# Software-pipelining the source-row split, transpose and xT copy one tile ahead in the softmax loop, and reordering the Vector work inside the segment-sum passes

A Trainium2 kernel in raw Bass, reviewed for correctness before it was run.

## The reference

~~~python
import numpy as np
import jax
import jax.numpy as jnp
def _softmax(x, axis=-1):
    return jax.nn.softmax(x, axis=axis)
def _gelu(x):
    return jax.nn.gelu(x, approximate=True)
def _silu(x):
    return jax.nn.silu(x)
def _sigmoid(x):
    return jax.nn.sigmoid(x)
def _layernorm(x, axis=-1, eps=1e-05):
    m = jnp.mean(x, axis=axis, keepdims=True)
    v = jnp.var(x, axis=axis, keepdims=True)
    return (x - m) / jnp.sqrt(v + eps)
def _scatter_add(tgt, idx, src, axis=0):
    return tgt.at[idx].add(src)
def _segment_sum(src, seg, n):
    return jax.ops.segment_sum(src, seg, n)
kernel_name = 'mk_gnn_resnorm_d4_gnn_r64_e3e996'
def setup_inputs(seed: int=0):
    np.random.seed(seed)
    _w = jnp.asarray
    def _rec_inputs():
        import jax
        import jax.numpy as jnp
        _gk = jax.random.key(seed)
        x = -0.0004402 + 1 * jax.random.normal(jax.random.fold_in(_gk, 1), (100000, 16), jnp.float32)
        src = jax.random.randint(jax.random.fold_in(_gk, 2), (50000,), 0, 100000, jnp.int32)
        dst = jnp.minimum((100000 * jax.random.uniform(jax.random.fold_in(_gk, 3), (50000,)) ** 2.0).astype(jnp.int32), 99999)
        _o = jnp.argsort(dst, stable=True)
        src = src[_o]
        dst = dst[_o]
        edge_attr_16 = -3.57403e-05 + 0.999761 * jax.random.normal(jax.random.fold_in(_gk, 12), (50000, 16), jnp.float32)
        edge_type_8 = jax.random.randint(jax.random.fold_in(_gk, 14), (50000,), 0, 8, jnp.int32)
        return (x, src, dst, edge_attr_16, edge_type_8)
    x, src, dst, edge_attr_16, edge_type_8 = _rec_inputs()
    def _L0_gnn_setup():
        import jax, jax.numpy as jnp
        import numpy as np
        N_NODES = 30000
        N_EDGES = 300000
        IN_FEATS = 16
        OUT_FEATS = 16
        EDGE_DIM = 16
        key = jax.random.key(seed)
        ks = jax.random.split(key, 8)
        feat = jax.random.normal(ks[0], (N_NODES, IN_FEATS), dtype=jnp.float32)
        efeat = jax.random.normal(ks[1], (N_EDGES, EDGE_DIM), dtype=jnp.float32)
        W_msg = jax.random.normal(ks[2], (EDGE_DIM, IN_FEATS * OUT_FEATS), dtype=jnp.float32) * 0.1
        b_msg = jnp.zeros((IN_FEATS * OUT_FEATS,), dtype=jnp.float32)
        W_attn = jax.random.normal(ks[3], (EDGE_DIM, IN_FEATS * OUT_FEATS), dtype=jnp.float32) * 0.1
        b_attn = jnp.zeros((IN_FEATS * OUT_FEATS,), dtype=jnp.float32)
        src = jax.random.randint(ks[4], (N_EDGES,), 0, N_NODES, dtype=jnp.int32)
        dst = jax.random.randint(ks[5], (N_EDGES,), 0, N_NODES, dtype=jnp.int32)
        return {'feat': feat, 'efeat': efeat, 'W_msg': W_msg, 'b_msg': b_msg, 'W_attn': W_attn, 'b_attn': b_attn, 'src': src, 'dst': dst}
    _L0_gnn_all = _L0_gnn_setup()
    _L0_gnn_in = {k: v for k, v in _L0_gnn_all.items() if k in ('W_msg', 'b_msg', 'W_attn', 'b_attn')}
    del _L0_gnn_all
    def _L1_gnn_setup():
        import jax, jax.numpy as jnp
        import numpy as np
        N_NODES = 50000
        N_EDGES = 12500
        D = 16
        key = jax.random.key(seed)
        k1, k2, k3, k4 = jax.random.split(key, 4)
        x = jax.random.normal(k1, (N_NODES, D), dtype=jnp.float32)
        edge_index = jax.random.randint(k2, (2, N_EDGES), 0, N_NODES, dtype=jnp.int64)
        W_tp = jax.random.normal(k3, (D, D, D), dtype=jnp.float32) * (1.0 / D)
        weight = jax.random.normal(k4, (D, D), dtype=jnp.float32) * 0.01
        bias = jnp.zeros((D,), dtype=jnp.float32)
        return {'x': x, 'edge_index': edge_index, 'W_tp': W_tp, 'weight': weight, 'bias': bias}
    _L1_gnn_all = _L1_gnn_setup()
    _L1_gnn_in = {k: v for k, v in _L1_gnn_all.items() if k in ('W_tp', 'weight', 'bias')}
    del _L1_gnn_all
    def _L2_gnn_setup():
        import jax, jax.numpy as jnp
        import numpy as np
        N_NODES = 3125
        N_EDGES = 50000
        F_IN = 16
        N_CLASSES = 16
        def _gin_conv(x, src, dst, eps, wa, ba, wb, bb, n_nodes):
            agg = jax.ops.segment_sum(x[src], dst, num_segments=n_nodes)
            h = (1.0 + eps) * x + agg
            h = jax.nn.relu(h @ wa + ba) @ wb + bb
            return h
        key = jax.random.key(seed)
        ks = jax.random.split(key, 8)
        s = 1.0 / np.sqrt(F_IN)
        return {'x': jax.random.normal(ks[0], (N_NODES, F_IN), dtype=jnp.float32), 'edge_index': jax.random.randint(ks[1], (2, N_EDGES), 0, N_NODES, dtype=jnp.int32), 'eps1': jnp.zeros((), dtype=jnp.float32), 'w1a': jax.random.normal(ks[2], (F_IN, 16), dtype=jnp.float32) * s, 'b1a': jnp.zeros((16,), dtype=jnp.float32), 'w1b': jax.random.normal(ks[3], (16, 16), dtype=jnp.float32) * 0.25, 'b1b': jnp.zeros((16,), dtype=jnp.float32), 'eps2': jnp.zeros((), dtype=jnp.float32), 'w2a': jax.random.normal(ks[4], (16, N_CLASSES), dtype=jnp.float32) * 0.25, 'b2a': jnp.zeros((N_CLASSES,), dtype=jnp.float32), 'w2b': jax.random.normal(ks[5], (N_CLASSES, N_CLASSES), dtype=jnp.float32) * 0.25, 'b2b': jnp.zeros((N_CLASSES,), dtype=jnp.float32)}
    _L2_gnn_all = _L2_gnn_setup()
    _L2_gnn_in = {k: v for k, v in _L2_gnn_all.items() if k in ('eps1', 'w1a', 'b1a', 'w1b', 'b1b', 'eps2', 'w2a', 'b2a', 'w2b', 'b2b')}
    del _L2_gnn_all
    def _L3_gnn_setup():
        import jax, jax.numpy as jnp
        import numpy as np
        N_NODES = 100000
        N_EDGES = 15625
        MSG_DIM = 16
        HID_DIM = 16
        N_EDGE_TYPE = 8
        key = jax.random.key(seed)
        ks = jax.random.split(key, 9)
        features = jax.random.normal(ks[0], (N_NODES, HID_DIM), dtype=jnp.float32)
        edge_src = jax.random.randint(ks[1], (N_EDGES,), 0, N_NODES, dtype=jnp.int32)
        edge_dst = jax.random.randint(ks[2], (N_EDGES,), 0, N_NODES, dtype=jnp.int32)
        edge_type = jax.random.randint(ks[3], (N_EDGES,), 0, N_EDGE_TYPE, dtype=jnp.int32)
        edge_emb = jax.random.normal(ks[4], (N_EDGE_TYPE, MSG_DIM * HID_DIM), dtype=jnp.float32) * 0.1
        s = 1.0 / np.sqrt(HID_DIM)
        w_ih = jax.random.uniform(ks[5], (3 * HID_DIM, MSG_DIM), minval=-s, maxval=s, dtype=jnp.float32)
        w_hh = jax.random.uniform(ks[6], (3 * HID_DIM, HID_DIM), minval=-s, maxval=s, dtype=jnp.float32)
        b_ih = jax.random.uniform(ks[7], (3 * HID_DIM,), minval=-s, maxval=s, dtype=jnp.float32)
        b_hh = jax.random.uniform(ks[8], (3 * HID_DIM,), minval=-s, maxval=s, dtype=jnp.float32)
        return {'features': features, 'edge_src': edge_src, 'edge_dst': edge_dst, 'edge_type': edge_type, 'edge_emb': edge_emb, 'w_ih': w_ih, 'w_hh': w_hh, 'b_ih': b_ih, 'b_hh': b_hh}
    _L3_gnn_all = _L3_gnn_setup()
    _L3_gnn_in = {k: v for k, v in _L3_gnn_all.items() if k in ('edge_emb', 'w_ih', 'w_hh', 'b_ih', 'b_hh')}
    del _L3_gnn_all
    return {'x': x, 'src': src, 'dst': dst, 'edge_attr_16': edge_attr_16, 'edge_type_8': edge_type_8, 'L0_gnn_W_msg': _L0_gnn_in['W_msg'], 'L0_gnn_b_msg': _L0_gnn_in['b_msg'], 'L0_gnn_W_attn': _L0_gnn_in['W_attn'], 'L0_gnn_b_attn': _L0_gnn_in['b_attn'], 'L1_gnn_W_tp': _L1_gnn_in['W_tp'], 'L1_gnn_weight': _L1_gnn_in['weight'], 'L1_gnn_bias': _L1_gnn_in['bias'], 'L2_gnn_eps1': _L2_gnn_in['eps1'], 'L2_gnn_w1a': _L2_gnn_in['w1a'], 'L2_gnn_b1a': _L2_gnn_in['b1a'], 'L2_gnn_w1b': _L2_gnn_in['w1b'], 'L2_gnn_b1b': _L2_gnn_in['b1b'], 'L2_gnn_eps2': _L2_gnn_in['eps2'], 'L2_gnn_w2a': _L2_gnn_in['w2a'], 'L2_gnn_b2a': _L2_gnn_in['b2a'], 'L2_gnn_w2b': _L2_gnn_in['w2b'], 'L2_gnn_b2b': _L2_gnn_in['b2b'], 'L3_gnn_edge_emb': _L3_gnn_in['edge_emb'], 'L3_gnn_w_ih': _L3_gnn_in['w_ih'], 'L3_gnn_w_hh': _L3_gnn_in['w_hh'], 'L3_gnn_b_ih': _L3_gnn_in['b_ih'], 'L3_gnn_b_hh': _L3_gnn_in['b_hh']}
def reference(x, src, dst, edge_attr_16, edge_type_8, L0_gnn_W_msg, L0_gnn_b_msg, L0_gnn_W_attn, L0_gnn_b_attn, L1_gnn_W_tp, L1_gnn_weight, L1_gnn_bias, L2_gnn_eps1, L2_gnn_w1a, L2_gnn_b1a, L2_gnn_w1b, L2_gnn_b1b, L2_gnn_eps2, L2_gnn_w2a, L2_gnn_b2a, L2_gnn_w2b, L2_gnn_b2b, L3_gnn_edge_emb, L3_gnn_w_ih, L3_gnn_w_hh, L3_gnn_b_ih, L3_gnn_b_hh):
    import jax
    import jax.numpy as jnp
    def _L0_gnn_ref(feat, efeat, W_msg, b_msg, W_attn, b_attn, src, dst):
        import jax, jax.numpy as jnp
        import numpy as np
        N_NODES = 30000
        N_EDGES = 300000
        IN_FEATS = 16
        OUT_FEATS = 16
        EDGE_DIM = 16
        N, in_f = feat.shape
        E = efeat.shape[0]
        w_m = (efeat @ W_msg + b_msg).reshape(E, in_f, -1)
        w_a = (efeat @ W_attn + b_attn).reshape(E, in_f, -1)
        h_src = feat[src][:, :, None]
        e1 = w_m * h_src
        e2 = w_a * h_src
        seg_max = jax.ops.segment_max(e2, dst, num_segments=N)
        ex = jnp.exp(e2 - seg_max[dst])
        denom = jax.ops.segment_sum(ex, dst, num_segments=N)
        attn = ex / denom[dst]
        ft = jax.ops.segment_sum(e1 * attn, dst, num_segments=N)
        return ft.sum(axis=1)
    def _L1_gnn_ref(x, edge_index, W_tp, weight, bias):
        import jax, jax.numpy as jnp
        import numpy as np
        N_NODES = 50000
        N_EDGES = 12500
        D = 16
        row, col = (edge_index[0], edge_index[1])
        xr = x[row]
        xc = x[col]
        messages = jnp.einsum('eu,ev,uvw->ew', xr, xc, W_tp)
        out = jnp.zeros((x.shape[0], D), dtype=x.dtype).at[row].add(messages)
        return out @ weight.T + bias
    def _L2_gnn_ref(x, edge_index, eps1, w1a, b1a, w1b, b1b, eps2, w2a, b2a, w2b, b2b):
        import jax, jax.numpy as jnp
        import numpy as np
        N_NODES = 3125
        N_EDGES = 50000
        F_IN = 16
        N_CLASSES = 16
        def _gin_conv(x, src, dst, eps, wa, ba, wb, bb, n_nodes):
            agg = jax.ops.segment_sum(x[src], dst, num_segments=n_nodes)
            h = (1.0 + eps) * x + agg
            h = jax.nn.relu(h @ wa + ba) @ wb + bb
            return h
        src, dst = (edge_index[0], edge_index[1])
        n = x.shape[0]
        h = jax.nn.relu(_gin_conv(x, src, dst, eps1, w1a, b1a, w1b, b1b, n))
        h = _gin_conv(h, src, dst, eps2, w2a, b2a, w2b, b2b, n)
        return jax.nn.log_softmax(h, axis=1)
    def _L3_gnn_ref(features, edge_src, edge_dst, edge_type, edge_emb, w_ih, w_hh, b_ih, b_hh):
        import jax, jax.numpy as jnp
        import numpy as np
        N_NODES = 100000
        N_EDGES = 15625
        MSG_DIM = 16
        HID_DIM = 16
        N_EDGE_TYPE = 8
        n_nodes = features.shape[0]
        A = edge_emb[edge_type].reshape(-1, MSG_DIM, HID_DIM)
        h_src = features[edge_src]
        msg = jnp.einsum('emh,eh->em', A, h_src)
        m = jax.ops.segment_sum(msg, edge_dst, num_segments=n_nodes)
        gi = m @ w_ih.T + b_ih
        gh = features @ w_hh.T + b_hh
        i_r, i_z, i_n = jnp.split(gi, 3, axis=-1)
        h_r, h_z, h_n = jnp.split(gh, 3, axis=-1)
        r = jax.nn.sigmoid(i_r + h_r)
        z = jax.nn.sigmoid(i_z + h_z)
        n = jnp.tanh(i_n + r * h_n)
        h_new = (1.0 - z) * n + z * features
        return h_new
    edge_index = jnp.stack([src, dst])
    x = _layernorm(x + _L0_gnn_ref(x, edge_attr_16, L0_gnn_W_msg, L0_gnn_b_msg, L0_gnn_W_attn, L0_gnn_b_attn, src, dst), axis=-1)
    x = _layernorm(x + _L1_gnn_ref(x, edge_index, L1_gnn_W_tp, L1_gnn_weight, L1_gnn_bias), axis=-1)
    x = _layernorm(x + _L2_gnn_ref(x, edge_index, L2_gnn_eps1, L2_gnn_w1a, L2_gnn_b1a, L2_gnn_w1b, L2_gnn_b1b, L2_gnn_eps2, L2_gnn_w2a, L2_gnn_b2a, L2_gnn_w2b, L2_gnn_b2b), axis=-1)
    x = _layernorm(x + _L3_gnn_ref(x, src, dst, edge_type_8, L3_gnn_edge_emb, L3_gnn_w_ih, L3_gnn_w_hh, L3_gnn_b_ih, L3_gnn_b_hh), axis=-1)
    return x
_drawn_inputs = setup_inputs
def setup_inputs(seed=0):
    import zlib
    import numpy as np
    out = dict(_drawn_inputs(seed))
    spreads = {'L0_gnn_b_msg': (0.0, 0.1),
     'L0_gnn_b_attn': (0.0, 0.547),
     'L1_gnn_bias': (0.0, 0.1),
     'L2_gnn_b1a': (0.0, 0.277),
     'L2_gnn_b1b': (0.0, 0.1),
     'L2_gnn_b2a': (0.0, 0.1),
     'L2_gnn_b2b': (0.0, 0.1)}
    factors = {}
    for name, (base, spread) in spreads.items():
        noise = np.random.default_rng([zlib.crc32(name.encode()), seed]).standard_normal(out[name].shape)
        drawn = base * np.exp(spread * noise) if base else spread * noise
        out[name] = jnp.asarray(drawn.astype(out[name].dtype))
    for name, factor in factors.items():
        out[name] = (out[name] * factor).astype(out[name].dtype)
    return out
~~~

## The kernel before

This version passed the check below.

Parts that the change does not touch are left out, as marked.

~~~python
from contextlib import ExitStack
import concourse.bass as bass
from concourse import mybir
FP32 = mybir.dt.float32
BF16 = mybir.dt.bfloat16
I32 = mybir.dt.int32
U32 = mybir.dt.uint32
ALU = mybir.AluOpType
ACT = mybir.ActivationFunctionType
AX = mybir.AxisListType.X
P = 128
F = 16
N_NODES = 100000
N_EDGES = 50000
TYPES = 8
SLOTS = 56
NODE_TILE = P * SLOTS
NODE_TILES = -(-N_NODES // NODE_TILE)
NP = NODE_TILES * NODE_TILE
PACK = P // F
PACKS = SLOTS // PACK
W = SLOTS * F
ET = 512
TILES = -(-N_EDGES // ET)
EP = TILES * ET
SUB = ET // P
CH = 2
PARTS = 3
GJ = 7
G = GJ * P
GROUPS = EP // G
PASSES = 4
COLS = EP // P
LOOP_FROM, LOOP_TO, DEPTH = 6, TILES - 2, 5
CLEARS = (LOOP_TO - LOOP_FROM) // 2
CLEAR_SLOTS = -(-PASSES * (NP + G) // (CLEARS * P))
CLEAR_ROWS = CLEAR_SLOTS * P
EPS = 1e-5
FAR = -1e30
C_ID, C_TRI, C_BLK, C_TRASH, C_IOTA, C_SELO = 0, 128, 128 + G, 136 + G, 136 + G + GJ, 144 + G + GJ
C_N = C_SELO + F
# ... lines 42 to 44 left out
A_N = 324
def build_program(nc, x, ef, wlog, repcon, src_t, dst_t, next_t, type_t, src_row, dst_row, prev_row,
# ... lines 47 to 49 left out
    with ctx:
        def sb(name, shape, dt=FP32):
            return ctx.enter_context(nc.sbuf_tensor(name, shape, dt))
        def sem(name):
            return ctx.enter_context(nc.semaphore(name))
        def pair(name):
            return [sem(name + "0"), sem(name + "1")]
        def dram(name, shape, dt=FP32):
            return nc.dram_tensor(name, shape, dt).ap()
# ... lines 59 to 147 left out
        ps = [ctx.enter_context(nc.psum_tensor(f"ps{k}", [P, 1024], FP32)) for k in range(4)]
# ... lines 149 to 194 left out
        NODE_HALF = NODE_TILES // 2
# ... lines 196 to 205 left out
        NODE_PHASES = 5
# ... lines 207 to 214 left out
        def _(sp):
# ... lines 216 to 284 left out
            def sum_pass(k, gather_row, key_t, key_row, with_types):
                base = GROUPS * k
                def step(i, c):
                    b = c % 2
                    if later(i, c, 2) or k:
                        wait(y_gathered[b], 2 * i * 8 * GJ + 16 * GJ * (base // 2 + c // 2))
                        wait(sidx_done, base + 2 * i + c - 1)
                    cols = bass.ds((2 * i + c) * GJ, GJ)
                    sp.dma_start(gidx[b][:, :], gather_row[:, cols]).then_inc(sum_in[b], 16)
# ... lines 294 to 301 left out
            for b in range(2):
                wait(ft_scattered[b], 16 * SUB * TILES // 2)
            node_stage(0)
            sum_pass(0, dst_t, src_t, src_row, False)
            wait(added, 16 * GJ * GROUPS)
            node_stage(1)
            sum_pass(1, src_t, dst_t, dst_row, False)
            wait(added, 16 * GJ * GROUPS * 2)
            node_stage(2)
            sum_pass(2, src_t, dst_t, dst_row, False)
            wait(added, 16 * GJ * GROUPS * 3)
            node_stage(3)
            sum_pass(3, src_t, dst_t, dst_row, True)
            wait(added, 16 * GJ * GROUPS * 4)
            node_stage(4)
        @block.gpsimd
        def _(pool):
            pool.iota(kspare[:, :], pattern=[[P, COLS]], base=NP, channel_multiplier=1).then_inc(spare_made, 1)
            def step(i, c):
                if inside(i, c, TILES):
# ... lines 322 to 325 left out
                    pool.tensor_tensor(mfar[:, :, :], mx[c % 2][:, :, 0:ET],
                                       far[c % 2][:, :].unsqueeze(1).broadcast_to((P, CH, ET)),
                                       ALU.add).then_inc(mfar_done, 1)
                gather(i, c + 2)
                if inside(i, c - 5, TILES):
# ... lines 331 to 337 left out
            def gather(i, c):
# ... lines 339 to 342 left out
                if later(i, c, 2):
                    pool.wait_ge(split_done, 5 * (2 * i + c - 1))
                pool.nop(nofuse=True)
                for k in range(SUB):
# ... lines 347 to 353 left out
            def sum_pass(k, table, stage_before):
# ... lines 355 to 357 left out
                def gather(i, c):
                    if not inside(i, c, GROUPS):
                        return
                    b = c % 2
                    pool.wait_ge(sum_in[b], 48 * i + 48 * (base // 2 + c // 2 + 1))
                    if later(i, c, 2) or k:
                        pool.wait_ge(comb_ps, base + 2 * i + c - 1)
                    if k == 3 and later(i, c, 2):
                        pool.wait_ge(zt_done, 2 * i + c - 1)
# ... lines 367 to 371 left out
                def step(i, c):
                    gather(i, c + 2)
                    b = c % 2
                    pool.wait_ge(comb_sb, base + 2 * i + c + 1)
                    pool.wait_ge(sidx_done, base + 2 * i + c + 1)
                    if later(i, c, 1) or k:
                        pool.wait_ge(added, 32 * GJ * i + 16 * GJ * (base + c))
                    pool.nop(nofuse=True)
                    for j in range(GJ):
                        pool.indirect_dma_start(sums_all, bass.IndirectOffsetOnAxis(ap=sidx[b][:, j:j + 1], axis=0),
                                                cmb[b][:, j, :], None, compute_op=ALU.add).then_inc(added, 16)
                gather(0, 0)
                gather(0, 1)
                if k == 0:
                    pool.wait_ge(sums_zero, 16 * CLEARS)
                group_steps(pool, step)
            sum_pass(0, x1_t, 0)
            sum_pass(1, x2_t, 1)
            sum_pass(2, h_t, 2)
            sum_pass(3, x3_t, 3)
        @block.scalar
        def _(act):
            def step(i, c):
                b = c % 2
                if inside(i, c, TILES):
                    act.wait_ge(xT_ps, 2 * i + c + 1)
                    if later(i, c, 1):
                        act.wait_ge(h_ps, 2 * i + c)
                    act.activation(xT[:, :], ps[3][0:PARTS * F, 0:ET], ACT.Copy).then_inc(xT_sb, 1)
                    act.wait_ge(h_ps, 2 * i + c + 1)
                    if later(i, c, 1):
                        act.wait_ge(e1_done, 2 * i + c)
                    act.activation(flat(hS), ps[2][:, :], ACT.Copy).then_inc(h_sb, 1)
                if inside(i, c - 4, TILES):
                    act.wait_ge(ft_ps, 2 * i + c - 4 + 1)
                    if later(i, c - 4, 2):
                        act.wait_ge(ft_scattered[b], 16 * SUB * nth(i, c - 4))
                    act.activation(fts[b][:, :], ps[3][:, 512:512 + SUB * F], ACT.Copy).then_inc(ft_sb, 1)
                if inside(i, c - 2, TILES):
                    act.wait_ge(den_done, 2 * i + c - 2 + 1)
                    if later(i, c - 2, 1):
                        act.wait_ge(inv_done, 2 * i + c - 2)
                    act.activation(lnd[:, :, :], den[b][:, :, :], ACT.Ln).then_inc(ln_done, 1)
                    act.wait_ge(ln_done, 2 * i + c - 2 + 1)
                    if later(i, c - 2, 1):
                        act.wait_ge(rat_done, 2 * i + c - 2)
                    act.activation(inv[:, :, :], lnd[:, :, :], ACT.Exp, scale=-1.0).then_inc(inv_done, 1)
                if inside(i, c, TILES):
                    act.wait_ge(u_done, 2 * i + c + 1)
                    act.activation(uu[b][:, :, :], uu[b][:, :, :], ACT.Exp).then_inc(p_done, 1)
                    act.wait_ge(d_done, 2 * i + c + 1)
                    act.activation(dd[b][:, :, :], dd[b][:, :, :], ACT.Exp).then_inc(c_done, 1)
            softmax_steps(act, step)
            def norm(ph, i, c):
                n = node_count(ph, i, c)
                act.wait_ge(s_xm, n + 1)
                act.activation(sq[:, :], xm[:, :], ACT.Square).then_inc(s_sq, 1)
                act.wait_ge(s_ve, n + 1)
                act.activation(st[:, 3, :], st[:, 2, :], ACT.Sqrt).then_inc(s_sd, 1)
            def both(eng, body):
                with eng.Fori(0, NODE_HALF) as i:
                    body(i, 0)
                    body(i, 1)
            def sum_pass(k):
                base = GROUPS * k
                def step(i, c):
                    b = c % 2
                    n = 2 * i + c
                    if k == 3:
                        act.wait_ge(ztT_ps, n + 1)
                        if later(i, c, 2):
                            act.wait_ge(ym_ps, n - 1)
                        act.activation(ztT[b], ps[0][:, 0:W], ACT.Copy).then_inc(ztT_sb, 1)
                        act.wait_ge(ym_ps, n + 1)
                        if later(i, c, 2):
                            act.wait_ge(comb_ps, base + n - 1)
                        act.activation(ym[b], ps[1][:, 0:GJ * F], ACT.Copy).then_inc(ym_sb, 1)
                    act.wait_ge(comb_ps, base + n + 1)
                    if later(i, c, 2) or k:
                        act.wait_ge(added, 32 * GJ * i + 16 * GJ * (base + c - 1))
                    act.activation(cmb[b][:, :, :].rearrange("p a b -> p (a b)"),
                                   ps[3][:, 512 * b:512 * b + GJ * F], ACT.Copy).then_inc(comb_sb, 1)
                group_steps(act, step)
            both(act, lambda i, c: norm(0, i, c))
            sum_pass(0)
            def bilinear(i, c):
                for g in range(PACKS):
# ... lines 459 to 461 left out
                    act.activation(sT[n_par(c, g)], ps[0][:, 512 * n_par(c, g):512 * n_par(c, g) + P],
                                   ACT.Copy).then_inc(b_tsb, 1)
                norm(1, i, c)
            both(act, bilinear)
            sum_pass(1)
            def gin(q, i, c):
                n = NODE_TILES * q + 2 * i + c
                act.wait_ge(g_tps, n + 1)
                act.activation(yT, ps[0][:, 0:W], ACT.Copy).then_inc(g_tsb, 1)
                act.wait_ge(g_hps, n + 1)
                act.activation(hT, ps[1][:, 0:W], ACT.Relu, bias=prm[:, A_B1A + q:A_B1A + q + 1]).then_inc(g_hsb, 1)
# ... lines 473 to 484 left out
            def gru(i, c):
                n = 2 * i + c
                act.wait_ge(u_tps, n + 1)
                act.activation(mT, ps[0][:, 0:W], ACT.Copy).then_inc(u_tsb, 1)
                act.activation(yT, ps[1][:, 0:W], ACT.Copy).then_inc(u_tsb, 1)
                act.wait_ge(u_g, PACKS * (n + 1))
                act.activation(gates[0], gates[0], ACT.Sigmoid).then_inc(u_sig, 1)
                act.activation(gates[1], gates[1], ACT.Sigmoid).then_inc(u_sig, 1)
                act.wait_ge(u_in, n + 1)
                act.activation(nn, gates[2], ACT.Tanh).then_inc(u_n, 1)
                norm(4 - 1, i, c)
            both(act, gru)
        @block.tensor
        def _(pe):
            pe.wait_ge(cst_in, 80)
            pe.wait_ge(casts, 2)
            for u in range(F):
                last = pe.matmul(ps[0][:, u * F:(u + 1) * F], prm16[:, F + u * P:F + (u + 1) * P], prm16[:, 0:F],
                                 start=True, stop=True)
            last.then_inc(w_tp, 1)
            def step(i, c):
                b = c % 2
                n = 2 * i + c
                if inside(i, c, TILES):
                    pe.wait_ge(split_done, 5 * (n + 1))
                    if later(i, c, 1):
                        pe.wait_ge(xT_sb, n)
                    for k in range(SUB):
                        last = pe.matmul(ps[3][0:PARTS * F, k * P:(k + 1) * P],
                                         xp[:, k, :, :].rearrange("p a f -> p (a f)"), identb[:, :],
                                         start=True, stop=True)
                    last.then_inc(xT_ps, 1)
                if inside(i, c - 4, TILES):
                    pe.wait_ge(rat_done, n - 3)
                    if later(i, c - 4, 1):
                        pe.wait_ge(ft_sb, n - 4)
                    for k in range(SUB):
                        for h in range(CH):
                            last = pe.matmul(ps[3][:, 512 + k * F:512 + (k + 1) * F],
                                             rat[b][:, h, k * P:(k + 1) * P], selo, start=h == 0, stop=h == CH - 1)
                    last.then_inc(ft_ps, 1)
                if inside(i, c, TILES):
                    pe.wait_ge(xT_sb, n + 1)
                    if later(i, c, 1):
                        pe.wait_ge(h_sb, n)
                    for h in range(CH):
                        last = pe.matmul(ps[2][:, h * ET:(h + 1) * ET], repsel[:, h * P:(h + 1) * P], xT[:, :],
                                         start=True, stop=True)
                    last.then_inc(h_ps, 1)
                    pe.wait_ge(main_in[b], 32 * (nth(i, c) + 1))
                    for k, used, made in ((0, e2_done, wa_ps), (1, e1_done, wm_ps)):
                        if later(i, c, 1):
                            pe.wait_ge(used, n)
                        elif k == 0:
                            pe.wait_ge(w_made, TYPES)
                        for h in range(CH):
                            last = pe.matmul(ps[k][:, h * ET:(h + 1) * ET],
                                             wl[:, (k * CH + h) * P:(k * CH + h + 1) * P], eft[b][:, :],
                                             start=True, stop=True)
                        last.then_inc(made, 1)
            softmax_steps(pe, step)
            def both(body):
                with pe.Fori(0, NODE_HALF) as i:
                    body(i, 0)
                    body(i, 1)
            def sum_pass(k):
                base = GROUPS * k
                def step(i, c):
                    b = c % 2
                    n = 2 * i + c
                    rows_of = yg[b]
                    if k == 3:
                        pe.wait_ge(zt_done, n + 1)
                        if later(i, c, 1):
                            pe.wait_ge(ztT_sb, n)
                        for j in range(GJ):
                            last = pe.matmul(ps[0][:, j * P:(j + 1) * P], zt[b][:, j * P:(j + 1) * P], ident,
                                             start=True, stop=True)
                        last.then_inc(ztT_ps, 1)
# ... lines 564 to 572 left out
                    else:
                        pe.wait_ge(y_gathered[b], 16 * GJ * i + 16 * GJ * (base // 2 + c // 2 + 1))
                        row = lambda j: yg[b][:, j, :]
                    pe.wait_ge(eq_done, base + n + 1)
                    if later(i, c, 2) or k:
                        pe.wait_ge(comb_sb, base + n - 1)
                    for t in range(GJ):
                        for j in range(t, GJ):
# ... lines 581 to 586 left out
            def bilinear(i, c):
                wait_loaded(pe, 1, i, c)
                for g in range(PACKS):
# ... lines 590 to 592 left out
                    pe.matmul(ps[0][:, 512 * par_:512 * par_ + P], ain[c][:, g * P:(g + 1) * P], ident,
                              start=True, stop=True).then_inc(b_tps, 1)
                    pe.wait_ge(b_tsb, 2 + n + 1)
                    for k in range(PACK // 2):
# ... lines 597 to 606 left out
            def gin(q, i, c):
# ... lines 608 to 614 left out
                pe.matmul(ps[1][:, 0:512], bd[2 * q][:, :], yT[:, 0:512], start=True, stop=True)
                pe.matmul(ps[1][:, 512:W], bd[2 * q][:, :], yT[:, 512:W], start=True, stop=True).then_inc(g_hps, 1)
                pe.wait_ge(g_hsb, n + 1)
                for g in range(PACKS):
# ... lines 619 to 625 left out
            def gru(i, c):
# ... lines 627 to 634 left out
                for g in range(PACKS):
# ... lines 636 to 638 left out
                    pe.matmul(bank, mT[:, g * P:(g + 1) * P], bdg[0][:, :], start=True, stop=False)
                    pe.matmul(bank, yT[:, g * P:(g + 1) * P], bdg[1][:, :], start=False, stop=True).then_inc(u_ps, 1)
            both(gru)
        @block.vector
        def _(dve):
# ... lines 644 to 651 left out
            dve.wait_ge(k_same, 1)
            dve.tensor_scalar(kt[:, :], kd[:, :], -1.0, -FAR, ALU.add, ALU.mult).then_inc(k_far, 1)
            dve.wait_ge(next_in, 32)
            dve.wait_ge(spare_made, 1)
            dve.tensor_tensor(kd[:, :], ka[:, :], kb[:, :], ALU.is_equal).then_inc(k_same, 1)
            dve.tensor_tensor(kt2[:, :], kspare[:, :], ka[:, :], ALU.subtract).then_inc(k_d, 1)
            dve.wait_ge(k_same, 2)
            dve.wait_ge(k_d, 1)
            dve.tensor_tensor(kt2[:, :], kt2[:, :], kd[:, :], ALU.mult).then_inc(k_m, 1)
            dve.wait_ge(k_m, 1)
            dve.tensor_tensor(ko[:, :], kt2[:, :], ka[:, :], ALU.add).then_inc(k_idx, 1)
            dve.wait_ge(cst_in, 80)
            dve.tensor_copy(repsel[:, :], repf[:, :]).then_inc(casts, 1)
            dve.tensor_copy(identb[:, :], ident).then_inc(casts, 1)
            blk = cst[:, C_BLK:C_BLK + PACK]
            bmask = blk.unsqueeze(2).broadcast_to((P, PACK, F))
            for k, a in enumerate((A_W1A, A_W1B, A_W2A, A_W2B)):
                dve.tensor_tensor(bd[k][:, :].rearrange("p (j f) -> p j f", f=F),
                                  prm[:, a:a + F].unsqueeze(1).broadcast_to((P, PACK, F)), bmask,
                                  ALU.mult).then_inc(w_bias, 1)
            for k, a, cols in ((0, A_WIH, (0, 1, 2, None)), (1, A_WHH, (0, 1, None, 2))):
                for q, g in enumerate(cols):
# ... lines 674 to 676 left out
                    else:
                        dve.tensor_tensor(o.rearrange("p (j f) -> p j f", f=F),
                                          prm[:, a + g * F:a + (g + 1) * F].unsqueeze(1).broadcast_to((P, PACK, F)),
                                          bmask, ALU.mult).then_inc(w_bias, 1)
            WEIGHTS_MADE = 16
            flatg = bgate[:, :, :].rearrange("p a b -> p (a b)")
            dve.tensor_tensor(flatg[:, 0:32], prm[:, A_BIH:A_BIH + 32], prm[:, A_BHH:A_BHH + 32],
                              ALU.add).then_inc(w_bias, 1)
            dve.tensor_copy(flatg[:, 32:48], prm[:, A_BIH + 32:A_BIH + 48]).then_inc(w_bias, 1)
            dve.tensor_copy(flatg[:, 48:64], prm[:, A_BHH + 32:A_BHH + 48]).then_inc(w_bias, 1)
            dve.tensor_scalar(prm[:, A_EPS1:A_EPS1 + 2], prm[:, A_EPS1:A_EPS1 + 2], 1.0, None,
                              ALU.add).then_inc(w_bias, 1)
            dve.wait_ge(w_tp, 1)
            for j in range(PACK):
                o = wbk[j // 4][:, (j % 4) * 256:(j % 4 + 1) * 256]
                dve.tensor_scalar(o, ps[0][:, 0:256], blk[:, j:j + 1], None, ALU.mult).then_inc(w_made, 1)
            dve.wait_ge(w_bias, WEIGHTS_MADE)
            def split(i, c):
                if not inside(i, c, TILES):
                    return
                n = 2 * i + c
                rows_, part = xg[c % 2], lambda a: xp[:, :, a, :]
                dve.wait_ge(x_gathered[c % 2], 16 * SUB * (nth(i, c) + 1))
                if later(i, c, 1):
                    dve.wait_ge(xT_ps, n)
                dve.tensor_copy(part(0), rows_[:, :, :]).then_inc(split_done, 1)
                dve.wait_ge(split_done, 5 * n + 1)
                dve.tensor_tensor(xr[0][:, :, :], rows_[:, :, :], part(0), ALU.subtract).then_inc(split_done, 1)
                dve.wait_ge(split_done, 5 * n + 2)
                dve.tensor_copy(part(1), xr[0][:, :, :]).then_inc(split_done, 1)
                dve.wait_ge(split_done, 5 * n + 3)
                dve.tensor_tensor(xr[1][:, :, :], xr[0][:, :, :], part(1), ALU.subtract).then_inc(split_done, 1)
                dve.wait_ge(split_done, 5 * n + 4)
                dve.tensor_copy(part(2), xr[1][:, :, :]).then_inc(split_done, 1)
            def step(i, c):
                n = 2 * i + c
                b = c % 2
                if inside(i, c, TILES):
                    dve.wait_ge(h_sb, n + 1)
                    dve.wait_ge(wa_ps, n + 1)
                    dve.tensor_tensor(e2f, ps[0][:, :], flat(hS), ALU.mult).then_inc(e2_done, 1)
                    dve.wait_ge(main_in[b], 32 * (nth(i, c) + 1))
                    if later(i, c, 1):
                        dve.tensor_copy(mx[b][:, :, 0:1], mx[1 - b][:, :, ET:ET + 1]).then_inc(m_first, 1)
                        dve.wait_ge(m_first, n)
                    dve.wait_ge(e2_done, n + 1)
                    for h in range(CH):
                        last = dve.tensor_tensor_scan(mx[b][:, h, 1:ET + 1], far[b][:, :], e2f[:, h * ET:(h + 1) * ET],
                                                      mx[b][:, h, 0:1], ALU.add, ALU.max)
                    last.then_inc(m_done, 1)
                    dve.wait_ge(wm_ps, n + 1)
                    dve.tensor_tensor(flat(e1[b]), ps[1][:, :], flat(hS), ALU.mult).then_inc(e1_done, 1)
                    dve.wait_ge(m_done, n + 1)
                    dve.tensor_tensor(uu[b][:, :, :], e2f.rearrange("p (h e) -> p h e", h=CH),
                                      mx[b][:, :, 1:ET + 1], ALU.subtract).then_inc(u_done, 1)
                    dve.wait_ge(mfar_done, n + 1)
                    dve.tensor_tensor(dd[b][:, :, :], mfar[:, :, :], mx[b][:, :, 1:ET + 1],
                                      ALU.subtract).then_inc(d_done, 1)
                split(i, c + 1)
                if inside(i, c - 1, TILES):
                    m = n - 1
                    o = 1 - b
                    dve.wait_ge(p_done, m + 1)
                    if later(i, c - 1, 1):
                        dve.wait_ge(num_done, m)
                    dve.tensor_tensor(qq[:, :, :], uu[o][:, :, :], e1[o][:, :, :], ALU.mult).then_inc(q_done, 1)
                    dve.wait_ge(c_done, m + 1)
                    for h in range(CH):
                        last = dve.tensor_tensor_scan(den[o][:, h, :], dd[o][:, h, :], uu[o][:, h, :],
                                                      den[1 - o][:, h, ET - 1:ET], ALU.mult, ALU.add)
                    last.then_inc(den_done, 1)
                    dve.wait_ge(q_done, m + 1)
                    for h in range(CH):
                        last = dve.tensor_tensor_scan(num[o][:, h, :], dd[o][:, h, :], qq[:, h, :],
                                                      num[1 - o][:, h, ET - 1:ET], ALU.mult, ALU.add)
                    last.then_inc(num_done, 1)
                if inside(i, c - 2, TILES):
# ... lines 754 to 757 left out
                    dve.wait_ge(num_done, m + 1)
                    dve.tensor_tensor(rat[b][:, :, :], num[b][:, :, :], inv[:, :, :], ALU.mult).then_inc(rat_done, 1)
            split(0, 0)
            softmax_steps(dve, step)
# ... lines 762 to 767 left out
            def norm(ph, n_norm, i, c, v):
                n = NODE_TILES * n_norm + 2 * i + c
                dve.wait_ge(v_done, n + 1)
                dve.tensor_reduce(st[:, 0, :], slots(v), AX, ALU.add).then_inc(s_sum, 1)
                dve.wait_ge(s_sum, n + 1)
                dve.scalar_tensor_tensor(slots(xm[:, :]), over(st[:, 0, :]), -1.0 / F, slots(v),
                                         ALU.mult, ALU.add).then_inc(s_xm, 1)
                dve.wait_ge(s_sq, n + 1)
                dve.tensor_reduce(st[:, 1, :], slots(sq[:, :]), AX, ALU.add).then_inc(s_vs, 1)
                dve.wait_ge(s_vs, n + 1)
                dve.tensor_scalar(st[:, 2, :], st[:, 1, :], 1.0 / F, EPS, ALU.mult, ALU.add).then_inc(s_ve, 1)
                dve.wait_ge(s_sd, n + 1)
                dve.reciprocal(st[:, 3, :], st[:, 3, :]).then_inc(s_rs, 1)
                dve.wait_ge(s_rs, n + 1)
                dve.tensor_tensor(slots(yout[c][:, :]), slots(xm[:, :]), over(st[:, 3, :]),
                                  ALU.mult).then_inc(y_done, 1)
            def sum_pass(k):
                base = GROUPS * k
                tri = cst[:, C_TRI:C_TRI + G]
                def step(i, c):
                    b = c % 2
                    n = 2 * i + c
                    dve.wait_ge(sum_in[b], 48 * i + 48 * (base // 2 + c // 2 + 1))
                    dve.tensor_copy(kcf[b][:, :], kcol[b][:, :]).then_inc(kcf_done, 1)
                    dve.wait_ge(kcf_done, base + n + 1)
                    if later(i, c, 2) or k:
                        dve.wait_ge(comb_ps, base + n - 1)
                    for j in range(GJ):
                        w = P * (j + 1)
                        last = dve.scalar_tensor_tensor(eqm[b][:, EQ0[j]:EQ0[j] + w], krow[b][:, 0:w],
                                                        kcf[b][:, j:j + 1], tri[:, G - w:G], ALU.is_equal, ALU.mult,
                                                        accum_out=cnt[b][:, j:j + 1])
                    last.then_inc(eq_done, 1)
                    dve.tensor_tensor(kdf[:, :], cst[:, C_TRASH:C_TRASH + GJ], kcf[b][:, :],
                                      ALU.subtract).then_inc(kdf_done, 1)
                    dve.wait_ge(eq_done, base + n + 1)
                    dve.wait_ge(kdf_done, base + n + 1)
                    dve.scalar_tensor_tensor(kmd[:, :], cnt[b][:, :], 1.5, kdf[:, :], ALU.is_gt,
                                             ALU.mult).then_inc(kmd_done, 1)
                    dve.wait_ge(kmd_done, base + n + 1)
                    if later(i, c, 2) or k:
                        dve.wait_ge(added, 32 * GJ * i + 16 * GJ * (base + c - 1))
                    dve.scalar_tensor_tensor(sidx[b][:, :], kmd[:, :], float(k * (NP + G)), kcf[b][:, :],
                                             ALU.add, ALU.add).then_inc(sidx_done, 1)
                    if k == 3:
                        dve.wait_ge(type_in[b], 16 * (nth(i, c) + 1))
                        dve.tensor_copy(tcf[b][:, :], tcol[b][:, :]).then_inc(tcf_done, 1)
                        dve.wait_ge(tcf_done, n + 1)
                        dve.wait_ge(y_gathered[b], 16 * GJ * i + 16 * GJ * (base // 2 + c // 2 + 1))
                        if later(i, c, 2):
                            dve.wait_ge(ztT_ps, n - 1)
                        iota = cst[:, C_IOTA:C_IOTA + TYPES].unsqueeze(2).broadcast_to((P, TYPES, F))
                        for j in range(GJ):
                            last = dve.scalar_tensor_tensor(
                                zt[b][:, j * P:(j + 1) * P].rearrange("p (k f) -> p k f", f=F), iota,
                                tcf[b][:, j:j + 1], yg[b][:, j, :].unsqueeze(1).broadcast_to((P, TYPES, F)),
                                ALU.is_equal, ALU.mult)
                        last.then_inc(zt_done, 1)
                group_steps(dve, step)
            def first(i, c):
                wait_loaded(dve, 0, i, c)
                dve.tensor_tensor(vv[:, :], xin[c][:, :], ain[c][:, :], ALU.add).then_inc(v_done, 1)
                norm(0, 0, i, c, vv[:, :])
            both(first)
            sum_pass(0)
            dve.memset(zz, 0.0).then_inc(b_prod, 4)
            dve.memset(vv[:, :], 0.0).then_inc(b_ps, 8)
            dve.memset(xm[:, :], 0.0).then_inc(b_tsb, 2)
            def bilinear(i, c):
                wait_loaded(dve, 1, i, c)
                x_s = slots(xin[c][:, :])
                for g in range(PACKS):
                    for k in range(PACK // 2):
                        n = ((2 * i + c) * PACKS + g) * 4 + k
                        bank = ps[1 + k // 2][:, 512 * (k % 2):512 * (k % 2 + 1)]
                        s0 = g * PACK + 2 * k
                        dve.wait_ge(b_ps, 8 + n + 1)
                        dve.tensor_tensor(prod[k % 2].rearrange("p (s u w) -> p s u w", s=2, u=F),
                                          bank.rearrange("p (s u w) -> p s u w", s=2, u=F),
                                          x_s[:, s0:s0 + 2, :].unsqueeze(3).broadcast_to((P, 2, F, F)),
                                          ALU.mult).then_inc(b_prod, 1)
                        dve.wait_ge(b_prod, n + 5)
                        dve.tensor_reduce(slots(zz)[:, s0:s0 + 2, :],
                                          prod[k % 2].rearrange("p (s u w) -> p s w u", s=2, u=F),
                                          AX, ALU.add).then_inc(b_z, 1)
                m = 2 * i + c
                dve.wait_ge(b_z, 4 * PACKS * (m + 1))
                dve.tensor_tensor(slots(zz), slots(zz),
                                  prm[:, A_BTP:A_BTP + F].unsqueeze(1).broadcast_to((P, SLOTS, F)),
                                  ALU.add).then_inc(b_zb, 1)
                dve.wait_ge(b_zb, m + 1)
                dve.tensor_tensor(vv[:, :], zz, xin[c][:, :], ALU.add).then_inc(v_done, 1)
                norm(1, 1, i, c, vv[:, :])
            both(bilinear)
            sum_pass(1)
            def gin(q, ph, i, c, dst):
                n = NODE_TILES * q + 2 * i + c
                wait_loaded(dve, ph, i, c)
                dve.scalar_tensor_tensor(yy, xin[c][:, :], prm[:, A_EPS1 + q:A_EPS1 + q + 1], ain[c][:, :],
                                         ALU.mult, ALU.add).then_inc(g_y, 1)
                dve.wait_ge(g_ops, n + 1)
                a = A_B1B + F * q
                dve.tensor_tensor(slots(dst), slots(ps[2][:, 0:W]),
                                  prm[:, a:a + F].unsqueeze(1).broadcast_to((P, SLOTS, F)),
                                  ALU.add).then_inc(g_o, 1)
                dve.wait_ge(g_o, n + 1)
            def gin_first(i, c):
# ... lines 875 to 878 left out
            def gin_second(i, c):
# ... lines 880 to 882 left out
                dve.wait_ge(l_max, n + 1)
                dve.tensor_tensor(slots(zc), slots(zz), over(st[:, 4, :]), ALU.subtract).then_inc(l_zc, 1)
                dve.wait_ge(l_ex, n + 1)
                dve.tensor_reduce(st[:, 4, :], slots(ex), AX, ALU.add).then_inc(l_se, 1)
                dve.wait_ge(l_zc, n + 1)
                dve.tensor_tensor(vv[:, :], zc, rin[c][:, :], ALU.add).then_inc(l_t, 1)
                dve.wait_ge(l_ln, n + 1)
                dve.wait_ge(l_t, n + 1)
                dve.tensor_tensor(slots(vv[:, :]), slots(vv[:, :]), over(st[:, 5, :]),
                                  ALU.subtract).then_inc(v_done, 1)
                norm(3, 2, i, c, vv[:, :])
            both(gin_second)
            sum_pass(3)
            def gru(i, c):
# ... lines 897 to 907 left out
                dve.wait_ge(u_g, PACKS * (n + 1))
                dve.tensor_tensor(rh, gates[0], gates[3], ALU.mult).then_inc(u_rh, 1)
                dve.wait_ge(u_rh, n + 1)
                dve.tensor_tensor(gates[2], rh, gates[2], ALU.add).then_inc(u_in, 1)
                dve.wait_ge(u_n, n + 1)
                dve.tensor_tensor(zx, xin[c][:, :], nn, ALU.subtract).then_inc(u_zx, 1)
                dve.wait_ge(u_zx, n + 1)
                dve.tensor_tensor(rh, zx, gates[1], ALU.mult).then_inc(u_zd, 1)
                dve.tensor_tensor(vv[:, :], nn, xin[c][:, :], ALU.add).then_inc(l_t, 1)
                dve.wait_ge(u_zd, n + 1)
                dve.wait_ge(l_t, NODE_TILES + n + 1)
                dve.tensor_tensor(vv[:, :], vv[:, :], rh, ALU.add).then_inc(v_done, 1)
                norm(4, 3, i, c, vv[:, :])
            both(gru)
def kernel(**inputs):
# ... lines 923 to 930 left out
    tiled = lambda w: np.tile(w, (PACK, 1))
    on_all = lambda v: np.tile(v.reshape(1, -1), (P, 1))
# ... lines 933 to 945 left out
    par = np.concatenate([
        on_all(a["L1_gnn_bias"]), on_all(a["L2_gnn_b1b"]), on_all(a["L2_gnn_b2b"]),
        on_all(a["L3_gnn_b_ih"]), on_all(a["L3_gnn_b_hh"]),
        np.tile(a["L2_gnn_b1a"], PACK)[:, None], np.tile(a["L2_gnn_b2a"], PACK)[:, None],
# ... lines 950 to 954 left out
    wtp = np.tile(a["L1_gnn_W_tp"].transpose(2, 0, 1)[:, :, None, :], (1, 1, PACK, 1)).reshape(F, F * P)
    par16 = np.concatenate([a["L1_gnn_weight"].T, wtp], axis=1)
    arrays = {
# ... lines 958 to 961 left out
        "repcon": np.tile(rep.reshape(F, CH * P), (PARTS, 1)),
# ... lines 963 to 970 left out
    args = [nc.dram_tensor(f"in_{k}", v.shape, mybir.dt.from_np(v.dtype), kind="ExternalInput").ap()
            for k, v in arrays.items()]
    out = nc.dram_tensor("out_x", (NP, F), FP32, kind="ExternalOutput").ap()
# ... lines 974 to 977 left out
~~~

## The change

The chain that prepares gathered source rows (three-way bf16 split on Vector, transpose on Tensor, PSUM evacuation to `xT` on Scalar) is moved a tile ahead of the main work. `xT` for tile n+1 should then be ready by the time tile n+1 starts. Vector runs `split(i, c + 1)` first in a step, Tensor ends a step with `transpose(i, c + 1)`, and Scalar runs `copy_xT(i, c + 1)` before the two exponentials. In the last sum pass Vector makes `zt` before the scatter indices, so that Tensor can start its transposes sooner.

~~~diff
--- before.py
+++ after.py
@@ -393,12 +393,8 @@
         def _(act):
             def step(i, c):
                 b = c % 2
                 if inside(i, c, TILES):
-                    act.wait_ge(xT_ps, 2 * i + c + 1)
-                    if later(i, c, 1):
-                        act.wait_ge(h_ps, 2 * i + c)
-                    act.activation(xT[:, :], ps[3][0:PARTS * F, 0:ET], ACT.Copy).then_inc(xT_sb, 1)
                     act.wait_ge(h_ps, 2 * i + c + 1)
                     if later(i, c, 1):
                         act.wait_ge(e1_done, 2 * i + c)
                     act.activation(flat(hS), ps[2][:, :], ACT.Copy).then_inc(h_sb, 1)
@@ -415,13 +411,22 @@
                     act.wait_ge(ln_done, 2 * i + c - 2 + 1)
                     if later(i, c - 2, 1):
                         act.wait_ge(rat_done, 2 * i + c - 2)
                     act.activation(inv[:, :, :], lnd[:, :, :], ACT.Exp, scale=-1.0).then_inc(inv_done, 1)
+                copy_xT(i, c + 1)
                 if inside(i, c, TILES):
                     act.wait_ge(u_done, 2 * i + c + 1)
                     act.activation(uu[b][:, :, :], uu[b][:, :, :], ACT.Exp).then_inc(p_done, 1)
                     act.wait_ge(d_done, 2 * i + c + 1)
                     act.activation(dd[b][:, :, :], dd[b][:, :, :], ACT.Exp).then_inc(c_done, 1)
+            def copy_xT(i, c):
+                if not inside(i, c, TILES):
+                    return
+                act.wait_ge(xT_ps, 2 * i + c + 1)
+                if later(i, c, 1):
+                    act.wait_ge(h_ps, 2 * i + c)
+                act.activation(xT[:, :], ps[3][0:PARTS * F, 0:ET], ACT.Copy).then_inc(xT_sb, 1)
+            copy_xT(0, 0)
             softmax_steps(act, step)
             def norm(ph, i, c):
                 n = node_count(ph, i, c)
                 act.wait_ge(s_xm, n + 1)
@@ -504,17 +509,8 @@
             last.then_inc(w_tp, 1)
             def step(i, c):
                 b = c % 2
                 n = 2 * i + c
-                if inside(i, c, TILES):
-                    pe.wait_ge(split_done, 5 * (n + 1))
-                    if later(i, c, 1):
-                        pe.wait_ge(xT_sb, n)
-                    for k in range(SUB):
-                        last = pe.matmul(ps[3][0:PARTS * F, k * P:(k + 1) * P],
-                                         xp[:, k, :, :].rearrange("p a f -> p (a f)"), identb[:, :],
-                                         start=True, stop=True)
-                    last.then_inc(xT_ps, 1)
                 if inside(i, c - 4, TILES):
                     pe.wait_ge(rat_done, n - 3)
                     if later(i, c - 4, 1):
                         pe.wait_ge(ft_sb, n - 4)
@@ -541,8 +537,22 @@
                             last = pe.matmul(ps[k][:, h * ET:(h + 1) * ET],
                                              wl[:, (k * CH + h) * P:(k * CH + h + 1) * P], eft[b][:, :],
                                              start=True, stop=True)
                         last.then_inc(made, 1)
+                transpose(i, c + 1)
+            def transpose(i, c):
+                if not inside(i, c, TILES):
+                    return
+                n = 2 * i + c
+                pe.wait_ge(split_done, 5 * (n + 1))
+                if later(i, c, 1):
+                    pe.wait_ge(xT_sb, n)
+                for k in range(SUB):
+                    last = pe.matmul(ps[3][0:PARTS * F, k * P:(k + 1) * P],
+                                     xp[:, k, :, :].rearrange("p a f -> p (a f)"), identb[:, :],
+                                     start=True, stop=True)
+                last.then_inc(xT_ps, 1)
+            transpose(0, 0)
             softmax_steps(pe, step)
             def both(body):
                 with pe.Fori(0, NODE_HALF) as i:
                     body(i, 0)
@@ -710,8 +720,9 @@
                 dve.tensor_copy(part(2), xr[1][:, :, :]).then_inc(split_done, 1)
             def step(i, c):
                 n = 2 * i + c
                 b = c % 2
+                split(i, c + 1)
                 if inside(i, c, TILES):
                     dve.wait_ge(h_sb, n + 1)
                     dve.wait_ge(wa_ps, n + 1)
                     dve.tensor_tensor(e2f, ps[0][:, :], flat(hS), ALU.mult).then_inc(e2_done, 1)
@@ -731,9 +742,8 @@
                                       mx[b][:, :, 1:ET + 1], ALU.subtract).then_inc(u_done, 1)
                     dve.wait_ge(mfar_done, n + 1)
                     dve.tensor_tensor(dd[b][:, :, :], mfar[:, :, :], mx[b][:, :, 1:ET + 1],
                                       ALU.subtract).then_inc(d_done, 1)
-                split(i, c + 1)
                 if inside(i, c - 1, TILES):
                     m = n - 1
                     o = 1 - b
                     dve.wait_ge(p_done, m + 1)
@@ -797,19 +807,8 @@
                         last = dve.scalar_tensor_tensor(eqm[b][:, EQ0[j]:EQ0[j] + w], krow[b][:, 0:w],
                                                         kcf[b][:, j:j + 1], tri[:, G - w:G], ALU.is_equal, ALU.mult,
                                                         accum_out=cnt[b][:, j:j + 1])
                     last.then_inc(eq_done, 1)
-                    dve.tensor_tensor(kdf[:, :], cst[:, C_TRASH:C_TRASH + GJ], kcf[b][:, :],
-                                      ALU.subtract).then_inc(kdf_done, 1)
-                    dve.wait_ge(eq_done, base + n + 1)
-                    dve.wait_ge(kdf_done, base + n + 1)
-                    dve.scalar_tensor_tensor(kmd[:, :], cnt[b][:, :], 1.5, kdf[:, :], ALU.is_gt,
-                                             ALU.mult).then_inc(kmd_done, 1)
-                    dve.wait_ge(kmd_done, base + n + 1)
-                    if later(i, c, 2) or k:
-                        dve.wait_ge(added, 32 * GJ * i + 16 * GJ * (base + c - 1))
-                    dve.scalar_tensor_tensor(sidx[b][:, :], kmd[:, :], float(k * (NP + G)), kcf[b][:, :],
-                                             ALU.add, ALU.add).then_inc(sidx_done, 1)
                     if k == 3:
                         dve.wait_ge(type_in[b], 16 * (nth(i, c) + 1))
                         dve.tensor_copy(tcf[b][:, :], tcol[b][:, :]).then_inc(tcf_done, 1)
                         dve.wait_ge(tcf_done, n + 1)
@@ -822,8 +821,19 @@
                                 zt[b][:, j * P:(j + 1) * P].rearrange("p (k f) -> p k f", f=F), iota,
                                 tcf[b][:, j:j + 1], yg[b][:, j, :].unsqueeze(1).broadcast_to((P, TYPES, F)),
                                 ALU.is_equal, ALU.mult)
                         last.then_inc(zt_done, 1)
+                    dve.tensor_tensor(kdf[:, :], cst[:, C_TRASH:C_TRASH + GJ], kcf[b][:, :],
+                                      ALU.subtract).then_inc(kdf_done, 1)
+                    dve.wait_ge(eq_done, base + n + 1)
+                    dve.wait_ge(kdf_done, base + n + 1)
+                    dve.scalar_tensor_tensor(kmd[:, :], cnt[b][:, :], 1.5, kdf[:, :], ALU.is_gt,
+                                             ALU.mult).then_inc(kmd_done, 1)
+                    dve.wait_ge(kmd_done, base + n + 1)
+                    if later(i, c, 2) or k:
+                        dve.wait_ge(added, 32 * GJ * i + 16 * GJ * (base + c - 1))
+                    dve.scalar_tensor_tensor(sidx[b][:, :], kmd[:, :], float(k * (NP + G)), kcf[b][:, :],
+                                             ALU.add, ALU.add).then_inc(sidx_done, 1)
                 group_steps(dve, step)
             def first(i, c):
                 wait_loaded(dve, 0, i, c)
                 dve.tensor_tensor(vv[:, :], xin[c][:, :], ain[c][:, :], ALU.add).then_inc(v_done, 1)
~~~

## The check

The check is the build for the chip, then a run in the instruction-level simulator with its race detector on. The run must end, and the outputs must be finite and agree with the reference within bounds. The ways it can end:

A. it passes
B. a data race: two accesses to the same memory (SBUF, PSUM or DRAM) that nothing orders, a PSUM bank conflict among them
C. a semaphore race: a wait that different increments can meet, or an increment or clear that is not ordered with a wait and can change what the wait sees
D. deadlock or hang: instructions wait on each other for ever, whether the build finds the cycle, the simulator stops, or the run times out
E. NaN or inf turns up in an output or on the way
F. wrong values: finite, but they differ from the reference by more than the check allows
G. a read of memory that was never written or still holds another tile's data, or an access out of bounds
H. the build refuses the kernel: no space, an operand or instruction that the hardware rules do not allow, or a check of the builder such as low-precision accumulation
I. the chip stops the program with an error

## The review, before the run

Write n for `2 * i + c`. TILES is 98, the loop covers n = 6..95, and GROUPS is 56.

**Order per engine**
- Tensor's instruction order does not change. The end of step n is the old start of step n+1, and `transpose(0, 0)` supplies the first one.
- Vector now runs split(n+1) before main(n).
- Scalar now runs xT(n+1) before the exponentials of n.

**Buffers of the moved chain**
- `xp`: split(n+1) waits `xT_ps` >= n+1, so transpose(n) has finished reading. Transpose(n+1) waits `split_done` >= 5(n+2).
- `ps[3]` bank 0: transpose(n+1) waits `xT_sb` >= n+1, so Scalar has read tile n. The ft product is in columns from 512, the other bank, and keeps its `ft_ps`/`ft_sb` pair.
- `xT`: copy_xT(n+1) waits `h_ps` >= n+1, so the matmul on tile n is done. The next one waits `xT_sb` >= n+2.
- `xg`: gather(n+2) still waits `split_done` >= 5(n+1), and split waits the full `16 * SUB * (nth + 1)`.
- `xr`: ordered by the `split_done` chain within Vector.

**Ordering lost by transitivity**
`split_done` for tile n+1 no longer implies that main(n) has run, so each follower needs its own wait.
- `hS` is rewritten after `e1_done`.
- `ps[0]` and `ps[1]` are rewritten after `e2_done` and `e1_done`; `ps[2]` after `h_sb`.
- The exponentials wait `u_done` and `d_done`.
- `den` reuse still follows `Ln`, because `Ln` precedes the exponentials on Scalar and Vector waits `p_done` and `c_done`.
- - Vector reads `ps[0]`/`ps[1]` and Scalar reads `ps[2]`/`ps[3]`, so the reorder makes no bank collision between Vector and Scalar.

**Deadlock, the place deserving least trust**
- Scalar's exponentials of n now sit behind xT(n+1). That needs transpose(n+1), hence split(n+1) plus Tensor's matmuls of n.
- Split(n+1) is first in Vector step n. It needs transpose(n) and gather(n+1), which Pool issues in step n-1 after mfar(n-1).
- Tensor's matmuls of n need `e2_done` and `e1_done` >= n, from Vector step n-1.
- Vector step n-1 needs `p_done`/`c_done` >= n-1 (Scalar step n-2) and `inv_done` >= n-2, which Scalar step n-1 produces before its own xT copy. Nothing needs the exponentials of n, so there is no cycle.
- Start: split(0), transpose(0) and xT(0) complete, then split(1) needs `xT_ps` >= 1 and gather(1). Pool's steps issue gather(c+2), so gathers 0 and 1 must be issued before them, without the `later` wait. Those lines are not shown, but the earlier version needed them too.
- End: split, transpose and copy of tile 97 happen in step 96; tile 98 is rejected by `inside`. The last looped step, 95, touches tile 96. Each semaphore keeps its total (`xT_ps` and `xT_sb` 98, `split_done` 490).

**Sum passes**
- For k < 3 the order is identical.
- For k = 3, zt(n) needs `type_in`, `y_gathered` for n and `ztT_ps` >= n-1. Gather(n) is issued in Pool step n-2, which needs `sum_in` for n, hence sidx(n-2), and comb(n-2) and zt(n-2). All are older than sidx(n).
- sidx(n) needs scatters only up to n-2, issued in Pool step n-2. sidx(n-2) needs scatters up to n-4, so Pool's gather(n) ahead of scatter(n-2) closes no cycle.
- `tcf`, `zt` and `yg` keep explicit waits. The index block keeps `eq_done`, `kdf_done`, `kmd_done` and `added`.
- `krow` and `kcol` reuse still follows `sidx_done`, which now comes later than before.

**Numerics, shapes, build**
No operand, dtype, slice or arithmetic changes. The new helpers are defined before they are called.

A 0.93, B 0.02, C 0.01, D 0.025, E 0.002, F 0.005, G 0.003, H 0.003, I 0.002.

Forecast: A

## The result

The version passed the check.

## Which parts matter

Each of these was run through the same check:

- the change without its part at lines 508 to 516 (from `if inside(i, c, TILES):`) of the kernel before: failed with a data race ("PsumBankConflict: PSUM bank conflict (core 0): Activation READ(ps3) and the earlier PE WRITE(ps3) both use PSUM bank 6, partitions 0-31, and nothing orders them: the earlier instruction is PE instruction #24 and engine Activation is only synchronized with PE instructions through #20. Two engines may not access one 2048-byte PSUM bank within the same 32-partition quadrant at the same time, reads included and whether or not their bytes overlap (here partitions 0-47 on PE and 0-47 on Activation): the bank is one single-ported RAM per partition and the hardw")
- the change without its part at lines 545 to 714 (from `softmax_steps(pe, step)`) of the kernel before: deadlocked ("DeadlockException: Deadlock detected! / simulate(): machine quiescent with 11 timeline(s) still parked — deadlock: /   core 0 I-2582: parked on SemWait { wait: SyncWait { sync_type: semaphore, id: 126, ant_name: Some("xT_ps"), wait_mode: sem_ge_imm, wait_value: Some(1), wait_reg: None }, receive_overhead_ns: 8 }")
- the change without its part at lines 801 to 826 (from `dve.tensor_tensor(kdf[:, :], cst[:, C_TRASH:C_TRASH + GJ], kcf[b][:, :`) of the kernel before: passed the check

## Why

**What moved.** On Tensor nothing changes order. `transpose(i, c + 1)` at the end of step n issues what the old block issued at the start of step n+1, and `transpose(0, 0)` supplies tile 0. On Vector, `split(i, c + 1)` now precedes the main work of tile n. On Scalar, the copy into `xT` for tile n+1 now precedes the two exponentials of tile n.

**PSUM bank under `ps[3][0:PARTS * F, 0:ET]`.** Tensor writes it and Scalar reads it. Transpose(n+1) waits `pe.wait_ge(xT_sb, n)` with its own, larger n, so the copy of the previous tile has finished. Scalar waits `act.wait_ge(xT_ps, 2 * i + c + 1)`.

One run shows how narrow this is. With the old block left in, every tile is transposed twice. The `xT_sb` wait counts only the copies of earlier tiles, and under `if later(i, c, 1):` tile 0 has none, so nothing orders the second transpose of a tile with Scalar's read of that tile. The detector reported bank 6. Its synchronized point, #20, fits the 16 weight matmuls plus `SUB` = 4 transposes, and #24 the second transpose of tile 0, if only matmuls are counted. The old block had to be removed along with adding the new one.

**Producer of `xT_ps`.** In the second run the part left out holds both Tensor's new calls and Vector's new `split` call. The waiter is `copy_xT(0, 0)`, placed before `softmax_steps(act, step)`. Its producer would be `last.then_inc(xT_ps, 1)` in `transpose(0, 0)`, before `softmax_steps(pe, step)`. That code is absent, so the wait for 1 is never met. This is a missing producer, not a cycle.

**No cycle in the full version.**
- The exponentials of n stand behind xT(n+1), which needs split(n+1), now first in Vector's step n, and Tensor's matmuls of n.
- Those matmuls need `e2_done` and `e1_done` at n, from Vector's step n-1.
- Vector's step n-1 needs `p_done` and `c_done` at n-1, from Scalar's step n-2, so it never needs the exponentials of n.

**SBUF reuse.**
- `xp` is rewritten only after `dve.wait_ge(xT_ps, n)`.
- `xT` is rewritten only after `act.wait_ge(h_ps, 2 * i + c)`. Dropping the `xp` wait would let Vector overtake Tensor's read (not run). The `xT` read is also covered by Tensor's order, since transpose(n+1), which the copy waits for, comes after the matmuls of n.
- `den` stays safe because Ln of the tile two back precedes the exponentials on Scalar, and Vector waits `p_done` before it writes that half again.

**Sum passes.** For k < 3 the order is the same, because the `zt` block is skipped. For k = 3, the index block keeps its `eq_done`, `kdf_done`, `kmd_done` and `added` waits. The run without this part also passed, so both orders pass the check.

**Not settled.** No run isolates Vector's move or Scalar's move alone. By reading, Scalar's early copy also works with the late `split`, since the main work of n does not need the exponentials of n (not run). Whether the change is faster is not shown.

## On a chip

The Trainium skill's page "PSUM — Partial Sum Buffer" says a bank collision on the chip is neither stalled nor arbitrated but ends in an error status with wrong data, so the `xT_ps`/`xT_sb` pair must hold under the chip's own timing. The semaphores in the code give that order whatever the timing. No run on a chip is shown.

## The review in hindsight

The forecast was right. Two steps decided it: the remark that Tensor's order does not change, which leaves only the Vector and Scalar moves to examine, and the chain ending in "Nothing needs the exponentials of n, so there is no cycle."

The `ps[3]` line, with "transpose(n+1) waits `xT_sb` >= n+1", names the pair that the first left-out run broke. The review also checked that totals are kept, "`xT_ps` and `xT_sb` 98", which a duplicated or missing transpose would have upset.

One gap: the review did not say that the `xT_sb` wait covers only earlier tiles, and that tile 0 has none, so that pair relies on each tile being transposed once. This did not affect the verdict. Its caution about the early gathers concerned lines that are not printed, and it marked them so.

## What to carry to other kernels

When a stage is moved one trip ahead with a prologue call, check that the old call is gone and the new one is present for every trip. Here a leftover copy gave a PSUM bank conflict and a missing one left a wait with no producer. A reuse wait that counts only earlier trips does not protect a stage that runs twice in one trip, and on the first trip the "later" guards drop even that wait. For a reorder within an engine, list what each moved wait needs and follow it back until every link belongs to an earlier trip or an earlier place in the same one.
